# A change to a kernel

A Trainium2 kernel in Tile. Each change is traced through the code before it is run; then its result is given, and at the end why.

## The inputs

From the reference program:

~~~python
kernel_name = 'mk_macaron_d1_jaxref_r8_c379bd'
_drawn_inputs = setup_inputs
def setup_inputs(seed: int=0):
    np.random.seed(seed)
    _w = jnp.asarray
    def _L0_attn_setup():
        import jax, jax.numpy as jnp
        import numpy as np
        import math
        DIM = 128
        NUM_HEADS = 16
        HEAD_DIM = DIM // NUM_HEADS
        MAX_BIAS = 8.0
        SCALE = HEAD_DIM ** (-0.5)
        def _alibi_slopes(n):
            def pow2(n):
                start = 2.0 ** (-2.0 ** (-(math.log2(n) - 3)))
                return [start * start ** i for i in range(n)]
            if math.log2(n).is_integer():
                return pow2(n)
            c = 2 ** math.floor(math.log2(n))
            return pow2(c) + _alibi_slopes(2 * c)[0::2][:n - c]
        def _rotate_half(t):
            t1, t2 = jnp.split(t, 2, axis=-1)
            return jnp.concatenate([-t2, t1], axis=-1)
        key = jax.random.key(seed)
        k1, k2, k3, k4 = jax.random.split(key, 4)
        B, N, C = (2, 256, DIM)
        x = jax.random.normal(k1, (B, N, C), dtype=jnp.float32)
        qkv_w = jax.random.normal(k2, (3 * C, C), dtype=jnp.float32) * C ** (-0.5)
        proj_w = jax.random.normal(k3, (C, C), dtype=jnp.float32) * C ** (-0.5)
        proj_b = jax.random.normal(k4, (C,), dtype=jnp.float32) * 0.01
        slopes = jnp.asarray(np.array(_alibi_slopes(NUM_HEADS), dtype=np.float32))
        return {'x': x, 'qkv_w': qkv_w, 'proj_w': proj_w, 'proj_b': proj_b, 'slopes': slopes}
    _L0_attn_in = _L0_attn_setup()
    def _L0_ffn_setup():
        import jax, jax.numpy as jnp
        import numpy as np
        D = 128
        F = 352
        E = 8
        TOP_K = 2
        key = jax.random.key(seed)
        ks = jax.random.split(key, 6)
        std = 0.02
        x = jax.random.normal(ks[0], (2, 256, D), dtype=jnp.float32)
        router_w = jax.random.normal(ks[1], (D, E), dtype=jnp.float32) * std
        w1 = jax.random.normal(ks[2], (E, D, F), dtype=jnp.float32) * std
        v1 = jax.random.normal(ks[3], (E, D, F), dtype=jnp.float32) * std
        w2 = jax.random.normal(ks[4], (E, F, D), dtype=jnp.float32) * std
        bias = jnp.zeros((D,), dtype=jnp.float32)
        return {'x': x, 'router_w': router_w, 'w1': w1, 'v1': v1, 'w2': w2, 'bias': bias}
    _L0_ffn_in = _L0_ffn_setup()
    _d = {'L0_attn_x': _L0_attn_in['x'], 'L0_attn_qkv_w': _L0_attn_in['qkv_w'], 'L0_attn_proj_w': _L0_attn_in['proj_w'], 'L0_attn_proj_b': _L0_attn_in['proj_b'], 'L0_attn_slopes': _L0_attn_in['slopes'], 'L0_ffn_router_w': _L0_ffn_in['router_w'], 'L0_ffn_w1': _L0_ffn_in['w1'], 'L0_ffn_v1': _L0_ffn_in['v1'], 'L0_ffn_w2': _L0_ffn_in['w2'], 'L0_ffn_bias': _L0_ffn_in['bias']}
    _x0 = _d['L0_attn_x']
    _d['L0_attn_x'] = jax.random.normal(jax.random.fold_in(jax.random.key(seed), 1), (8, 256, 128), dtype=_x0.dtype)
    del _x0
    return _d
def setup_inputs(seed=0):
    import zlib
    import numpy as np
    out = dict(_drawn_inputs(seed))
    spreads = {'L0_ffn_bias': (0.0, 0.1)}
    factors = {'L0_attn_proj_b': 5.756,
     'L0_ffn_router_w': 8.0,
     'L0_ffn_w1': 8.0,
     'L0_ffn_v1': 8.0,
     'L0_ffn_w2': 8.0}
    for name, (base, spread) in spreads.items():
        noise = np.random.default_rng([zlib.crc32(name.encode()), seed]).standard_normal(out[name].shape)
        drawn = base * np.exp(spread * noise) if base else spread * noise
        out[name] = jnp.asarray(drawn.astype(out[name].dtype))
    for name, factor in factors.items():
        out[name] = (out[name] * factor).astype(out[name].dtype)
    return out
~~~

## The kernel

This version passes the check below. Lines that stand in the diff are not repeated here, as marked.

~~~python
from contextlib import ExitStack
import concourse.bass as bass
import concourse.tile as tile
from concourse import mybir
from concourse.masks import make_identity
from concourse._compat import with_exitstack
F32 = mybir.dt.float32
I32 = mybir.dt.int32
AF = mybir.ActivationFunctionType
ALU = mybir.AluOpType
AX = mybir.AxisListType
P = 128
D = 128
E = 8
F = 352
NB, SEQ = 8, 256
NBLK = 4
TT = 4
TB = TT * P
H, HD = 16, 8
LN_EPS = 1e-5
C2 = 118
WW = 2 * F + 3 * D
REG = NB * SEQ + P
# ... lines 25 to 30 stand in the diff
    tc: tile.TileContext,
    x: bass.AP,
    qkv_wT: bass.AP,
    proj_wT: bass.AP,
    proj_b: bass.AP,
    slopes: bass.AP,
    router_w: bass.AP,
    w1: bass.AP,
    v1: bass.AP,
    w2: bass.AP,
    bias: bass.AP,
    rope: bass.AP,
    out: bass.AP,
):
    nc = tc.nc
    xf = x.rearrange("b (n p) d -> p (b n) d", p=P)
    of = out.rearrange("b (n p) d -> p (b n) d", p=P)
    const = ctx.enter_context(tc.tile_pool(name="const", bufs=1))
    res = ctx.enter_context(tc.tile_pool(name="res", bufs=1))
    work = ctx.enter_context(tc.tile_pool(name="work", bufs=2))
    PS = bass.MemoryType.PSUM
    ps_a = ctx.enter_context(tc.tile_pool(name="ps_a", bufs=4, space=PS))
    ps_b = ctx.enter_context(tc.tile_pool(name="ps_b", bufs=2, space=PS))
    ps_c = ctx.enter_context(tc.tile_pool(name="ps_c", bufs=2, space=PS))
    dram = ctx.enter_context(tc.tile_pool(name="dram", bufs=1, space=bass.MemoryType.DRAM))
    xs0 = []
    for b in range(NBLK):
        t = res.tile([P, TT, D], F32, tag=f"x0_{b}", name=f"x0_{b}")
        nc.sync.dma_start(t, xf[:, b * TT : (b + 1) * TT, :])
        xs0.append(t)
    rw = const.tile([P, E], F32, name="rw")
    nc.scalar.dma_start(rw, router_w)
    wall = const.tile([P, E, WW], F32, name="wall")
    hb = const.tile([P, D], F32, name="hb")
    pb = const.tile([P, D], F32, name="pb")
    sl = const.tile([P, H], F32, name="sl")
    nc.gpsimd.memset(wall[:, :, 2 * F + 2 * D :], 0.0)
    nc.scalar.dma_start(hb, bias.partition_broadcast(P))
    for e in range(E):
        nc.sync.dma_start(wall[:, e, 0:F], w1[e])
        nc.scalar.dma_start(wall[:, e, F : 2 * F], v1[e])
    for e in range(E):
        for c in range(3):
            n = min(C2, F - C2 * c)
            nc.sync.dma_start(
                wall[:n, e, 2 * F + c * D : 2 * F + (c + 1) * D], w2[e, C2 * c : C2 * c + n, :]
            )
    qkvT = const.tile([P, 3 * D], F32, name="qkvT")
    nc.sync.dma_start(qkvT, qkv_wT)
    pwT = const.tile([P, D], F32, name="pwT")
    nc.sync.dma_start(pwT, proj_wT)
    cs = const.tile([P, 2, 2, 2, HD], F32, name="cs")
    nc.sync.dma_start(cs, rope.rearrange("(n p) a b d -> p n a b d", p=P))
    nc.sync.dma_start(pb, proj_b.partition_broadcast(P))
# ... lines 85 to 92 stand in the diff
        out=tri, in_=tri, compare_op=ALU.is_gt, fill=0.0, base=0,
        pattern=[[1, E], [-1, E]], channel_multiplier=0,
    )
    before = const.tile([P, P], F32, name="before")
    nc.gpsimd.memset(before, 1.0)
    nc.gpsimd.affine_select(
        out=before, in_=before, compare_op=ALU.is_gt, fill=0.0, base=0,
        pattern=[[1, P]], channel_multiplier=-1,
    )
    ones = const.tile([P, P], F32, name="ones")
    nc.gpsimd.memset(ones, 1.0)
    def counting(shape, pattern, name):
        ci = const.tile(shape, I32, name=f"{name}_i")
        nc.gpsimd.iota(ci, pattern=pattern, base=0, channel_multiplier=0)
        cf = const.tile(shape, F32, name=name)
        nc.vector.tensor_copy(cf, ci)
        return cf
    regions = counting([P, E], [[REG, E]], "regions")
    steps128 = counting([P, E, 16], [[0, E], [P, 16]], "steps128")
    tiles = counting([P, NT, E], [[1, NT], [0, E]], "tiles")
    upto = const.tile([P, E, E], F32, name="upto")
    nc.gpsimd.memset(upto, 1.0)
    nc.gpsimd.affine_select(
        out=upto, in_=upto, compare_op=ALU.is_ge, fill=0.0, base=0,
        pattern=[[1, E], [-1, E]], channel_multiplier=0,
    )
    zeros = const.tile([P, D], F32, name="zeros")
    nc.gpsimd.memset(zeros, 0.0)
    hs = []
    for i in range(3):
# ... lines 123 to 133 stand in the diff
        nc.gpsimd.memset(t, 0.0)
        nc.gpsimd.memset(t[:, :, :, HD : HD + 1], 1.0)
        vpad.append(t)
    strip = SEQ + P
    alibi = const.tile([P, H, strip], F32, name="alibi")
# ... lines 139 to 145 stand in the diff
            nc.gpsimd.tensor_scalar(
                alibi[:, h, :], df, sl[:, h : h + 1], 8.0, ALU.mult, ALU.mult
            )
            yield
    def run(*gens):
# ... lines 151 to 180 stand in the diff
            self.xs = dram.tile([ROWS, D], F32, tag=f"xs{i}", name=f"xs{i}")
            self.ys = dram.tile([NT * P, D], F32, tag=f"ys{i}", name=f"ys{i}")
            self.pick = res.tile([P, NBLK, 2, TT, E], F32, tag="pick", name=f"pick{i}")
            self.row = res.tile([P, NBLK, 2, TT], I32, tag="row", name=f"row{i}")
            self.out_row = res.tile([P, NBLK, 2, TT], I32, tag="orow", name=f"orow{i}")
            apart(
                nc.scalar.dma_start(
                    self.xs[E * REG :, :].rearrange("(n p) d -> p n d", p=P),
                    zeros.unsqueeze(1).to_broadcast([P, SPARE, D]),
                ),
                f"xs{i}",
# ... lines 192 to 214 stand in the diff
        gt = work.tile(quad, F32, tag="r_gt", name=f"r_gt_{tag}")
# ... lines 216 to 232 stand in the diff
        upon = work.tile([P, TT + 1, E], F32, tag="r_upon", name=f"r_upon_{tag}", bufs=3)
        for t in range(TT):
            nc.vector.tensor_tensor(
                upon[:, t + 1], part.next if t == 0 else upon[:, t], pp[:, 1, t], ALU.add
            )
        row = work.tile(full, F32, tag="r_row", name=f"r_row_{tag}")
# ... lines 239 to 248 stand in the diff
            for t in range(TT):
                ins = nc.gpsimd.indirect_dma_start(
                    out=part.xs, in_=xn[:, t, :], in_offset=None,
# ... lines 252 to 262 stand in the diff
    def ffn_in(i, b):
        return dict(
# ... lines 265 to 279 stand in the diff
        nc.vector.tensor_copy(free, part.next)
        for e in range(E):
            r = nc.sync.value_load(free[0:1, e : e + 1], min_val=0, max_val=E * REG - P)
            apart(nc.sync.dma_start(part.xs[bass.ds(r, P), :], zeros), f"xs{i}")
        cnt = work.tile([P, E], F32, tag="t_cnt", name=f"t_cnt{i}")
        nc.vector.tensor_tensor(cnt, part.next, regions, ALU.subtract)
        more = work.tile([P, E, 16], F32, tag="t_more", name=f"t_more{i}", bufs=1)
        nc.vector.tensor_tensor(
            more, cnt.unsqueeze(2).to_broadcast([P, E, 16]), steps128, ALU.is_gt
        )
        nt = work.tile([P, E], F32, tag="t_nt", name=f"t_nt{i}")
        nc.vector.tensor_reduce(nt, more, AX.X, ALU.add)
        acc = work.tile([P, E, E], F32, tag="t_acc", name=f"t_acc{i}", bufs=1)
        nc.vector.tensor_tensor(
            acc, upto, nt.unsqueeze(1).to_broadcast([P, E, E]), ALU.mult
        )
        end = work.tile([P, E], F32, tag="t_end", name=f"t_end{i}")
        nc.vector.tensor_reduce(end, acc, AX.X, ALU.add)
        past = work.tile([P, NT, E], F32, tag="t_past", name=f"t_past{i}", bufs=1)
        wide = [P, NT, E]
        nc.vector.tensor_tensor(past, tiles, end.unsqueeze(1).to_broadcast(wide), ALU.is_ge)
        eid = work.tile([P, NT], F32, tag="t_eid", name=f"t_eid{i}")
        nc.vector.tensor_reduce(eid, past, AX.X, ALU.add)
        nc.vector.tensor_tensor(past, past, nt.unsqueeze(1).to_broadcast(wide), ALU.mult)
        first = work.tile([P, NT], F32, tag="t_first", name=f"t_first{i}")
        nc.vector.tensor_reduce(first, past, AX.X, ALU.add)
        nc.vector.tensor_tensor(first, tiles[:, :, 0], first, ALU.subtract)
        nc.vector.tensor_scalar(first, first, float(P), None, ALU.mult)
        table = work.tile([P, 2, NT], I32, tag="table", name=f"table{i}")
        nc.vector.scalar_tensor_tensor(
            table[:, 0], eid, float(REG), first, ALU.mult, ALU.add
        )
        nc.vector.tensor_scalar(table[:, 1], eid, float(E - 1), float(WW), ALU.min, ALU.mult)
        part.table = table
        move = work.tile([P, E], F32, tag="t_move", name=f"t_move{i}")
        nc.vector.tensor_tensor(move, end, nt, ALU.subtract)
        nc.vector.scalar_tensor_tensor(
            move, move, float(P), regions, ALU.mult, ALU.subtract
        )
        all_ = [P, NBLK * 2 * TT, E]
        pick = part.pick.rearrange("p b k t e -> p (b k t) e")
        nc.vector.tensor_tensor(pick, pick, move.unsqueeze(1).to_broadcast(all_), ALU.mult)
        by = work.tile([P, NBLK * 2 * TT], F32, tag="t_by", name=f"t_by{i}")
        nc.vector.tensor_reduce(by, pick, AX.X, ALU.add)
        nc.vector.tensor_tensor(
            part.out_row.rearrange("p b k t -> p (b k t)"),
            part.row.rearrange("p b k t -> p (b k t)"), by, ALU.add,
        )
    def ffn(part):
        i = part.i
        make_table(part)
        flat = wall.rearrange("p e w -> p (e w)")
        xts, hts, ws = {}, {}, {}
        def load(j):
            row = nc.sync.value_load(
                part.table[0:1, 0, j : j + 1], min_val=0, max_val=ROWS - P
            )
            xr = work.tile([P, D], F32, tag="xr", name=f"xr{i}_{j}", bufs=6)
            nc.sync.dma_start(xr, part.xs[bass.ds(row, P), :])
            return xr
        xrs = {j: load(j) for j in range(4)}
        def turn_x(j):
            pt = ps_b.tile([P, P], F32, tag="B", name=f"xT{i}_{j}")
            nc.tensor.transpose(pt, xrs.pop(j), ident)
            xts[j] = work.tile([P, P], F32, tag="xT", name=f"xTs{i}_{j}", bufs=3)
            nc.scalar.copy(xts[j], pt)
            ws[j] = nc.tensor.value_load(
                part.table[0:1, 1, j : j + 1], min_val=0, max_val=(E - 1) * WW
            )
        def hidden(j):
            xT = xts.pop(j)
            pg = ps_a.tile([P, F], F32, tag="A", name=f"g{i}_{j}")
            pv = ps_a.tile([P, F], F32, tag="A", name=f"v{i}_{j}")
            nc.tensor.matmul(pg, xT, flat[:, bass.ds(ws[j], F)], start=True, stop=True)
            nc.tensor.matmul(pv, xT, flat[:, bass.ds(ws[j] + F, F)], start=True, stop=True)
            gs = work.tile([P, F], F32, tag="wide", name=f"gs{i}_{j}", bufs=8)
            nc.scalar.activation(gs, pg, AF.Gelu)
            nc.vector.tensor_tensor(hs[j % 3][:, :F], gs, pv, ALU.mult)
        def turn_h(j):
            pt = ps_b.tile([P, 3, P], F32, tag="B", name=f"hT{i}_{j}")
            for c in range(3):
                nc.tensor.transpose(pt[:C2, c, :], hs[j % 3][:, c * C2 : (c + 1) * C2], ident)
            hts[j] = work.tile([P, 3, P], F32, tag="wide", name=f"hTs{i}_{j}", bufs=8)
            nc.vector.tensor_copy(hts[j][:C2], pt[:C2])
        def second(j):
            py = ps_c.tile([P, D], F32, tag="C", name=f"y{i}_{j}")
            for c in range(3):
                nc.tensor.matmul(
                    py, hts[j][:C2, c, :], flat[:C2, bass.ds(ws[j] + 2 * F + c * D, D)],
                    start=(c == 0), stop=(c == 2),
                )
            yo = work.tile([P, D], F32, tag="yo", name=f"yo{i}_{j}", bufs=4)
            nc.scalar.activation(yo, py, AF.Copy, scale=0.5)
            nc.sync.dma_start(part.ys[j * P : (j + 1) * P, :], yo)
        for j in range(NT + 3):
            if j + 4 < NT:
                xrs[j + 4] = load(j + 4)
            if j < NT:
                turn_x(j)
            if 0 <= j - 1 < NT:
                hidden(j - 1)
            if 0 <= j - 2 < NT:
                turn_h(j - 2)
            if 0 <= j - 3 < NT:
                second(j - 3)
# ... lines 385 to 391 stand in the diff
                nc.gpsimd.indirect_dma_start(
# ... lines 393 to 416 stand in the diff
        an[b] = res.tile([P, TB], F32, tag=f"xnT_{b}", name=f"anT_{b}")
# ... lines 418 to 557 stand in the diff
                pp[:, qb, :], oT[:, qb * P : (qb + 1) * P], pwT, start=True, stop=True
            )
# ... lines 560 to 613 stand in the diff
        run(ffn_sum(part1, b, ios2[b], y))
        nc.sync.dma_start(of[:, b * TT : (b + 1) * TT, :], y)
def _rope():
    import numpy as np
    inv = (1.0 / 10000.0 ** (np.arange(0, HD, 2, dtype=np.float32) / np.float32(HD))).astype(np.float32)
    fr = (np.arange(SEQ, dtype=np.float32)[:, None] * inv[None, :]).astype(np.float64)
    sin, cos = np.sin(fr), np.cos(fr)
    cos = np.concatenate([cos, cos], axis=1)
    sin = np.concatenate([-sin, sin], axis=1)
    scale = HD ** -0.5
    table = np.stack(
        [np.stack([cos * scale, cos], axis=1), np.stack([sin * scale, sin], axis=1)], axis=1
    )
    return np.ascontiguousarray(table.astype(np.float32))
def kernel(**inputs):
    import numpy as np
    import concourse.bacc as bacc
    from concourse.bass_utils import run_bass_kernel_spmd
    nc = bacc.Bacc("TRN2", target_bir_lowering=False, num_devices=1)
    given = {k: np.asarray(v) for k, v in inputs.items()}
    laid = {
        "x": given["L0_attn_x"],
        "qkv_wT": given["L0_attn_qkv_w"].T,
        "proj_wT": given["L0_attn_proj_w"].T,
        "proj_b": given["L0_attn_proj_b"],
        "slopes": given["L0_attn_slopes"],
        "router_w": given["L0_ffn_router_w"],
        "w1": given["L0_ffn_w1"],
        "v1": given["L0_ffn_v1"],
        "w2": given["L0_ffn_w2"],
        "bias": given["L0_ffn_bias"],
        "rope": _rope(),
    }
    arrays, args = {}, []
    for name, a in laid.items():
        a = np.ascontiguousarray(a)
        arrays[f"in_{name}_dram"] = a
        args.append(
            nc.dram_tensor(
                f"in_{name}_dram", a.shape, mybir.dt.from_np(a.dtype), kind="ExternalInput"
            ).ap()
        )
    args.append(nc.dram_tensor("out_0_dram", (NB, SEQ, D), F32, kind="ExternalOutput").ap())
    with tile.TileContext(nc) as tc:
        tile_macaron(tc, *args)
    r = run_bass_kernel_spmd(nc, [arrays], core_ids=[0])
    return r.results[0]["out_0_dram"]
~~~

## The check

Each version is built for the chip and then run in the instruction-level simulator with its race detector on. The run must end, and the outputs must be finite and agree with the reference within bounds. A version can fail by a data race, a semaphore race, a deadlock, NaN or inf, wrong values, a read of memory that it has not written, or a refusal by the build. The simulator fills memory that was never written with NaN and refuses most reads of bytes that still belong to an earlier tile. Tile gives a tile its slot at its first write; tiles of one tag take their slots in the order in which the code first writes them, while other ready work may be reordered; a deadlock over slots is found when the kernel is built.

## Change 1, to the kernel above

~~~diff
--- before.py
+++ after.py
@@ -25,6 +25,7 @@
 NT = (2 * NB * SEQ + E * (P - 1)) // P
 SPARE = NT - 2 * NB * SEQ // P
 ROWS = E * REG + SPARE * P
+HOP = 5
 @with_exitstack
 def tile_macaron(
     ctx: ExitStack,
@@ -85,8 +86,8 @@
     nc.sync.dma_start(sl, slopes.partition_broadcast(P))
     ident = const.tile([P, P], F32, name="ident")
     make_identity(nc, ident)
-    eps = const.tile([P, 1], F32, name="eps")
-    nc.vector.memset(eps, LN_EPS)
+    half = const.tile([P, TT], F32, name="half")
+    nc.vector.memset(half, -0.5)
     tri = const.tile([P, E, E], F32, name="tri")
     nc.gpsimd.memset(tri, 1.0)
     nc.gpsimd.affine_select(
@@ -123,11 +124,10 @@
         t = const.tile([P, 3 * C2], F32, tag=f"h{i}", name=f"h{i}")
         nc.gpsimd.memset(t[:, F:], 0.0)
         hs.append(t)
-    qkpad = []
-    for i in range(2):
-        t = const.tile([P, 2, H, 32], F32, tag=f"qkp{i}", name=f"qkp{i}")
-        nc.gpsimd.memset(t, 0.0)
-        qkpad.append(t)
+    mask = const.tile([P, 4], F32, name="mask")
+    nc.vector.tensor_reduce(
+        mask, ident.rearrange("p (i j d) -> p j i d", j=4, d=HD), AX.XY, ALU.add
+    )
     vpad = []
     for i in range(3):
         t = const.tile([P, 2, H, 32], F32, tag=f"vp{i}", name=f"vp{i}")
@@ -139,7 +139,7 @@
     def build_alibi():
         di = work.tile([P, strip], I32, tag="di", name="di", bufs=1)
         nc.gpsimd.iota(di, pattern=[[1, strip]], base=-P, channel_multiplier=-1)
-        df = work.tile([P, strip], F32, tag="df", name="df", bufs=1)
+        df = work.tile([P, 2 * SEQ], F32, tag="qkT", name="df")[:, :strip]
         nc.vector.tensor_copy(df, di)
         nc.vector.tensor_scalar(df, df, 0.0, None, ALU.min)
         for h in range(H):
@@ -151,30 +151,35 @@
         for g in gens:
             for _ in g:
                 pass
-    def ln_stats(xt, tag):
+    def ln_stats(xt, tag, eng):
         st = work.tile([P, TT, 6], F32, tag="st", name=f"st_{tag}")
         mv = work.tile([P, TT, 2], F32, tag="mv", name=f"mv_{tag}", bufs=4)
         for t in range(TT):
             nc.vector.bn_stats(st[:, t, :], xt[:, t, :])
+        for t in range(TT):
             nc.vector.bn_aggr(mv[:, t, :], st[:, t, :])
         rs = work.tile([P, TT], F32, tag="rs", name=f"rs_{tag}", bufs=4)
-        nc.scalar.activation(rs, mv[:, :, 1], AF.Sqrt, bias=eps)
+        nt = work.tile([P, 2, TT], F32, tag="nt", name=f"nt_{tag}", bufs=4)
+        eng.tensor_scalar(nt[:, 0], mv[:, :, 1], LN_EPS, None, ALU.add)
+        nc.gpsimd.tensor_tensor(rs, nt[:, 0], half, ALU.pow)
+        eng.tensor_tensor(nt[:, 1], rs, rs, ALU.mult)
+        eng.tensor_tensor(nt[:, 0], nt[:, 0], nt[:, 1], ALU.mult)
+        eng.tensor_scalar(nt[:, 0], nt[:, 0], -0.5, 1.5, ALU.mult, ALU.add)
+        eng.tensor_tensor(rs, rs, nt[:, 0], ALU.mult)
         return mv, rs
-    def ln_apply(xt, stats, xn, xnT, tag):
+    def ln_apply(xt, stats, xn, xnT, tag, eng):
         mv, rs = stats
-        nc.vector.reciprocal(rs, rs)
-        for t in range(TT):
-            nc.vector.tensor_scalar(
+        for t in range(TT):
+            eng.tensor_scalar(
                 xn[:, t, :], xt[:, t, :], mv[:, t, 0:1], rs[:, t : t + 1],
                 ALU.subtract, ALU.mult,
             )
-        yield
+        yield HOP
         pt = ps_b.tile([P, TB], F32, tag="B", name=f"lnT_{tag}")
         for t in range(TT):
             nc.tensor.transpose(pt[:, t * P : (t + 1) * P], xn[:, t, :], ident)
-        yield
         nc.scalar.copy(xnT, pt)
-        yield
+        yield HOP
     class Part:
         def __init__(self, i):
             self.i = i
@@ -192,23 +197,22 @@
             )
             self.next = regions
             self.table = None
-    def route(part, b, xn, xnT, io, tag):
+    def route(part, b, xn, xnT, io, tag, eng):
         pl = ps_c.tile([P, TT, E], F32, tag="C", name=f"rl_{tag}")
         for t in range(TT):
             nc.tensor.matmul(pl[:, t, :], xnT[:, t * P : (t + 1) * P], rw, start=True, stop=True)
-        yield
         mx = work.tile([P, TT], F32, tag="r_mx", name=f"r_mx_{tag}")
         sc = work.tile([P, TT, E], F32, tag="r_sc", name=f"r_sc_{tag}")
         sm = work.tile([P, TT], F32, tag="r_sm", name=f"r_sm_{tag}")
         full = [P, TT, E]
         nc.vector.tensor_reduce(mx, pl, AX.X, ALU.max)
         nc.vector.tensor_tensor(sc, pl, mx.unsqueeze(2).to_broadcast(full), ALU.subtract)
+        yield 2
         nc.scalar.activation(sc, sc, AF.Exp)
-        yield
+        yield 2
         nc.vector.tensor_reduce(sm, sc, AX.X, ALU.add)
         nc.vector.reciprocal(sm, sm)
-        nc.vector.tensor_tensor(sc, sc, sm.unsqueeze(2).to_broadcast(full), ALU.mult)
-        yield
+        eng.tensor_tensor(sc, sc, sm.unsqueeze(2).to_broadcast(full), ALU.mult)
         quad = [P, TT, E, E]
         other = sc.unsqueeze(2).to_broadcast(quad)
         own = sc.unsqueeze(3).to_broadcast(quad)
@@ -216,17 +220,17 @@
         eq = work.tile(quad, F32, tag="r_eq", name=f"r_eq_{tag}")
         nc.vector.tensor_tensor(gt, other, own, ALU.is_gt)
         nc.vector.tensor_tensor(eq, other, own, ALU.is_equal)
-        nc.vector.tensor_tensor(eq, eq, tri.unsqueeze(1).to_broadcast(quad), ALU.mult)
-        yield
-        nc.vector.tensor_tensor(gt, gt, eq, ALU.add)
+        eng.tensor_tensor(eq, eq, tri.unsqueeze(1).to_broadcast(quad), ALU.mult)
+        eng.tensor_tensor(gt, gt, eq, ALU.add)
+        yield HOP
         rank = work.tile(full, F32, tag="r_rank", name=f"r_rank_{tag}")
         nc.vector.tensor_reduce(rank, gt, AX.X, ALU.add)
         both = work.tile(full, F32, tag="r_both", name=f"r_both_{tag}")
         nc.vector.tensor_scalar(both, rank, 1.5, None, ALU.is_lt)
         pick = part.pick[:, b]
         for k in range(2):
-            nc.vector.tensor_scalar(pick[:, k], rank, float(k), None, ALU.is_equal)
-        yield
+            eng.tensor_scalar(pick[:, k], rank, float(k), None, ALU.is_equal)
+        yield HOP
         pp = ps_c.tile([P, 2, TT, E], F32, tag="C", name=f"rp_{tag}")
         nc.tensor.matmul(pp[:, 0], before, both, start=True, stop=True)
         nc.tensor.matmul(pp[:, 1], ones, both, start=True, stop=True)
@@ -239,10 +243,10 @@
         nc.vector.tensor_tensor(row[:, 0], pp[:, 0, 0], part.next, ALU.add)
         nc.vector.tensor_tensor(row[:, 1:], pp[:, 0, 1:], upon[:, 1:TT], ALU.add)
         part.next = upon[:, TT]
-        yield
         prod = work.tile([P, 2, TT, E], F32, tag="r_prod", name=f"r_prod_{tag}")
         pair = [P, 2, TT, E]
-        nc.vector.tensor_tensor(prod, pick, row.unsqueeze(1).to_broadcast(pair), ALU.mult)
+        eng.tensor_tensor(prod, pick, row.unsqueeze(1).to_broadcast(pair), ALU.mult)
+        yield HOP
         with nc.allow_low_precision("whole numbers below 2**24"):
             nc.vector.tensor_reduce(part.row[:, b], prod, AX.X, ALU.add)
         for k in range(2):
@@ -252,11 +256,11 @@
                     out_offset=bass.IndirectOffsetOnAxis(ap=part.row[:, b, k, t : t + 1], axis=0),
                 )
                 apart(ins, f"xs{part.i}")
-        yield
         prod = work.tile([P, 2, TT, E], F32, tag="r_prod", name=f"r_prodw_{tag}")
-        nc.vector.tensor_tensor(prod, pick, sc.unsqueeze(1).to_broadcast(pair), ALU.mult)
+        eng.tensor_tensor(prod, pick, sc.unsqueeze(1).to_broadcast(pair), ALU.mult)
+        yield HOP
         nc.vector.tensor_reduce(io["wt"], prod, AX.X, ALU.add)
-        yield
+        yield 1
     def apart(ins, group):
         tc.declare_no_dep(ins.ins, group=group, reason="rows of their own")
         tc.add_to_no_dep_group(group, ins.ins)
@@ -265,15 +269,15 @@
             wt=res.tile([P, 2, TT], F32, tag=f"wt_{b}", name=f"wt{i}_{b}"),
             xb=res.tile([P, TT, D], F32, tag=f"xb_{b}", name=f"xb{i}_{b}"),
         )
-    def ffn_prep(part, b, xt, stats, io):
+    def ffn_prep(part, b, xt, stats, io, eng):
         i = part.i
         nc.gpsimd.tensor_tensor(
             io["xb"], xt, hb.unsqueeze(1).to_broadcast([P, TT, D]), ALU.add
         )
         xn = res.tile([P, TT, D], F32, tag=f"xn_{b}", name=f"xn{i}_{b}")
-        xnT = work.tile([P, TB], F32, tag="et", name=f"xnT{i}_{b}", bufs=8)
-        yield from ln_apply(xt, stats, xn, xnT, f"f{i}_{b}")
-        yield from route(part, b, xn, xnT, io, f"f{i}_{b}")
+        xnT = work.tile([P, TB], F32, tag="xnT", name=f"xnT{i}_{b}")
+        yield from ln_apply(xt, stats, xn, xnT, f"f{i}_{b}", eng)
+        yield from route(part, b, xn, xnT, io, f"f{i}_{b}", eng)
     def make_table(part):
         i = part.i
         free = work.tile([P, E], I32, tag="t_free", name=f"t_free{i}")
@@ -385,7 +389,7 @@
     def ffn_sum(part, b, io, to):
         i = part.i
         yg = [
-            work.tile([P, TT, D], F32, tag="et", name=f"yg{i}_{b}_{k}", bufs=8) for k in range(2)
+            work.tile([P, TT, D], F32, tag="yg", name=f"yg{i}_{b}_{k}") for k in range(2)
         ]
         for t in range(TT):
             for k in range(2):
@@ -393,24 +397,23 @@
                     out=yg[k][:, t, :], out_offset=None, in_=part.ys,
                     in_offset=bass.IndirectOffsetOnAxis(ap=part.out_row[:, b, k, t : t + 1], axis=0),
                 )
-        yield
+        yield 4 * HOP
         for t in range(TT):
             for k in range(2):
                 nc.vector.scalar_tensor_tensor(
                     to[:, t, :], yg[k][:, t, :], io["wt"][:, k, t : t + 1],
                     io["xb"][:, t, :] if k == 0 else to[:, t, :], ALU.mult, ALU.add,
                 )
-            if t % 2:
-                yield
+            yield 1
     ios = [ffn_in(0, b) for b in range(NBLK)]
     nc.vector.tensor_scalar(hb, hb, 0.5, None, ALU.mult)
     part0 = Part(0)
     for b in range(NBLK):
-        run(ffn_prep(part0, b, xs0[b], ln_stats(xs0[b], f"f0_{b}"), ios[b]))
+        run(ffn_prep(part0, b, xs0[b], ln_stats(xs0[b], f"f0_{b}", nc.vector), ios[b], nc.vector))
     ffn(part0)
     run(build_alibi())
     x1b, an = {}, {}
-    def post1(b):
+    def post1(b, eng):
         x1 = work.tile([P, TT, D], F32, tag="x1", name=f"x1_{b}")
         yield from ffn_sum(part0, b, ios[b], x1)
         x1b[b] = res.tile([P, TT, D], F32, tag=f"xb_{b}", name=f"x1b_{b}")
@@ -418,140 +421,119 @@
         nc.gpsimd.tensor_tensor(
             x1b[b], x1, pb.unsqueeze(1).to_broadcast([P, TT, D]), ALU.add
         )
-        st = ln_stats(x1, f"a_{b}")
-        yield
-        xn = work.tile([P, TT, D], F32, tag="et", name=f"an_{b}", bufs=8)
-        yield from ln_apply(x1, st, xn, an[b], f"a_{b}")
+        st = ln_stats(x1, f"a_{b}", eng)
+        xn = work.tile([P, TT, D], F32, tag="an", name=f"an_{b}", bufs=1)
+        yield from ln_apply(x1, st, xn, an[b], f"a_{b}", eng)
     seqs = {}
     def att_prep(s):
         blk, off = s // 2, (s % 2) * SEQ
         qT = work.tile([P, 4, SEQ], F32, tag="qT", name=f"qT_{s}")
-        kT = work.tile([P, 4, SEQ], F32, tag="kT", name=f"kT_{s}")
+        qkT = work.tile([P, 2, SEQ], F32, tag="qkT", name=f"qkT_{s}")
         vs = vpad[s % 3]
-        seqs[s] = (qT, kT, vs)
+        seqs[s] = (qT, qkT, vs)
         pads = []
         for t in range(2):
             pq = ps_c.tile([P, 3 * D], F32, tag="C", name=f"qkv_{s}_{t}")
             nc.tensor.matmul(
                 pq, an[blk][:, off + t * P : off + (t + 1) * P], qkvT, start=True, stop=True
             )
-            yield
             nc.scalar.copy(
                 vs[:, t, :, 0:HD], pq[:, 2 * D :].rearrange("p (h d) -> p h d", d=HD)
             )
-            qk = pq[:, : 2 * D].rearrange("p (a h d) -> p a h d", a=2, d=HD)
+            qk = work.tile([P, 2, H, HD], F32, tag="qk", name=f"qk_{s}_{t}")
+            nc.scalar.copy(qk, pq[:, : 2 * D].rearrange("p (a h d) -> p a h d", a=2, d=HD))
             t1 = work.tile([P, 2, H, HD], F32, tag="t1", name=f"t1_{s}_{t}")
             t2 = work.tile([P, 2, H, HD], F32, tag="t2", name=f"t2_{s}_{t}")
             def tab(i, d0, d1):
                 return cs[:, t, i, :, d0:d1].unsqueeze(2).to_broadcast([P, 2, H, d1 - d0])
             h2 = HD // 2
-            nc.vector.tensor_tensor(t1, qk, tab(0, 0, HD), ALU.mult)
-            nc.vector.tensor_tensor(t2[:, :, :, 0:h2], qk[:, :, :, h2:HD], tab(1, 0, h2), ALU.mult)
-            nc.vector.tensor_tensor(t2[:, :, :, h2:HD], qk[:, :, :, 0:h2], tab(1, h2, HD), ALU.mult)
-            pad = qkpad[t]
-            nc.gpsimd.tensor_tensor(pad[:, :, :, 0:HD], t1, t2, ALU.add)
-            pads.append(pad)
-            yield
-        for a, dst in ((0, qT), (1, kT)):
-            for g2 in range(2):
-                pt = ps_b.tile([P, 2, SEQ], F32, tag="B", name=f"qkT_{s}_{a}_{g2}")
-                for gi in range(2):
-                    g = g2 * 2 + gi
-                    for t in range(2):
-                        nc.tensor.transpose(
-                            pt[:, gi, t * P : (t + 1) * P],
-                            pads[t][:, a, g * 4 : (g + 1) * 4, :].rearrange("p h d -> p (h d)"),
-                            ident,
-                        )
-                if g2 == 0:
-                    nc.scalar.copy(dst[:, 0:2, :], pt)
-                else:
-                    nc.vector.tensor_copy(dst[:, 2:4, :], pt)
-                yield
-    def scores(s, g, st):
-        qT, kT, _ = seqs[s]
-        ps = [
-            ps_a.tile([P, 2, SEQ], F32, tag="A", name=f"s_{s}_{g}_{j}") for j in range(4)
-        ]
-        for qb in range(2):
-            for j in range(4):
-                r = slice(32 * j, 32 * j + HD)
+            nc.gpsimd.tensor_tensor(t1, qk, tab(0, 0, HD), ALU.mult)
+            nc.gpsimd.tensor_tensor(t2[:, :, :, 0:h2], qk[:, :, :, h2:HD], tab(1, 0, h2), ALU.mult)
+            nc.gpsimd.tensor_tensor(t2[:, :, :, h2:HD], qk[:, :, :, 0:h2], tab(1, h2, HD), ALU.mult)
+            nc.gpsimd.tensor_tensor(t1, t1, t2, ALU.add)
+            pads.append(t1)
+            yield HOP
+        pt = ps_b.tile([P, 2, SEQ], F32, tag="B", name=f"qkT_{s}")
+        for a in range(2):
+            for t in range(2):
+                nc.tensor.transpose(
+                    pt[:, a, t * P : (t + 1) * P],
+                    pads[t][:, a].rearrange("p h d -> p (h d)"), ident,
+                )
+        nc.scalar.copy(qkT, pt)
+        for j in range(4):
+            nc.gpsimd.tensor_scalar(qT[:, j, :], qkT[:, 0, :], mask[:, j : j + 1], None, ALU.mult)
+        yield HOP
+    sb = [ps_a.tile([P, 2, SEQ], F32, tag="A", name=f"s_{i}") for i in range(4)]
+    def scores(s, j, qb):
+        qT, qkT, _ = seqs[s]
+        for i in range(4):
+            r = slice(32 * i, 32 * i + 32)
+            nc.tensor.matmul(
+                sb[i][:, qb, :], qT[r, j, qb * P : (qb + 1) * P], qkT[r, 1, :],
+                start=True, stop=True,
+            )
+    def exps(j, qb, es, least):
+        for i in range(4):
+            h = 4 * i + j
+            nc.vector.tensor_tensor_reduce(
+                out=es[i][:, qb, :], in0=sb[i][:, qb, :],
+                in1=alibi[:, h, P * (1 - qb) : P * (1 - qb) + SEQ],
+                scale=-1.0, scalar=3.0e38, op0=ALU.add, op1=ALU.min,
+                accum_out=least[:, qb, h : h + 1],
+            )
+            nc.scalar.activation(
+                es[i][:, qb, :], es[i][:, qb, :], AF.Exp,
+                bias=least[:, qb, h : h + 1], scale=-1.0,
+            )
+    def turn(s, j, i, es):
+        pt = ps_b.tile([P, 2, SEQ], F32, tag="B", name=f"eT_{s}_{j}_{i}")
+        for kc in range(2):
+            for qb in range(2):
+                nc.tensor.transpose(
+                    pt[:, kc, qb * P : (qb + 1) * P], es[i][:, qb, kc * P : (kc + 1) * P], ident
+                )
+        et = work.tile([P, 2, SEQ], F32, tag="et", name=f"et_{s}_{j}_{i}", bufs=8)
+        if i % 2:
+            nc.scalar.copy(et, pt)
+        else:
+            nc.vector.tensor_copy(et, pt)
+        return et
+    def values(s, j, ets):
+        vs = seqs[s][2]
+        po = ps_c.tile([P, SEQ], F32, tag="C", name=f"o_{s}_{j}")
+        for kc in range(2):
+            for i in range(4):
                 nc.tensor.matmul(
-                    ps[j][:, qb, :], qT[r, g, qb * P : (qb + 1) * P], kT[r, g, :],
-                    start=True, stop=True,
-                )
-        es = []
-        for j in range(4):
-            h = 4 * g + j
-            ex = work.tile([P, 2, SEQ], F32, tag="wide", name=f"ex_{s}_{h}", bufs=8)
-            for qb in range(2):
-                nc.vector.tensor_tensor_reduce(
-                    out=ex[:, qb, :], in0=ps[j][:, qb, :], in1=alibi[:, h, P * (1 - qb) : P * (1 - qb) + SEQ],
-                    scale=-1.0, scalar=3.0e38, op0=ALU.add, op1=ALU.min,
-                    accum_out=st["least"][:, qb, h : h + 1],
-                )
-                nc.scalar.activation(
-                    ex[:, qb, :], ex[:, qb, :], AF.Exp,
-                    bias=st["least"][:, qb, h : h + 1], scale=-1.0,
-                )
-            es.append(ex)
-        return es
-    def turn(s, g, es):
-        ets = []
-        for j in range(4):
-            pt = ps_b.tile([P, 2, SEQ], F32, tag="B", name=f"eT_{s}_{g}_{j}")
-            for kc in range(2):
-                for qb in range(2):
-                    nc.tensor.transpose(
-                        pt[:, kc, qb * P : (qb + 1) * P],
-                        es[j][:, qb, kc * P : (kc + 1) * P], ident,
-                    )
-            et = work.tile([P, 2, SEQ], F32, tag="et", name=f"et_{s}_{g}_{j}", bufs=8)
-            if j % 2:
-                nc.scalar.copy(et, pt)
-            else:
-                nc.vector.tensor_copy(et, pt)
-            ets.append(et)
-        return ets
-    def values(s, g, ets):
-        _, _, vs = seqs[s]
-        po = ps_c.tile([P, SEQ], F32, tag="C", name=f"o_{s}_{g}")
-        for kc in range(2):
-            for j in range(4):
-                nc.tensor.matmul(
-                    po[32 * j : 32 * (j + 1), :], vs[:, kc, 4 * g + j, :], ets[j][:, kc, :],
+                    po[32 * i : 32 * (i + 1), :], vs[:, kc, 4 * i + j, :], ets[i][:, kc, :],
                     start=(kc == 0), stop=(kc == 1),
                 )
-        oT = work.tile([P, SEQ], F32, tag="og", name=f"og_{s}_{g}")
+        oT = work.tile([P, SEQ], F32, tag="og", name=f"og_{s}_{j}")
         nc.scalar.copy(oT, po)
         return oT
-    def normalize(s, g, oT, st):
-        if g == 0:
-            st["o"] = work.tile([P, 2, D], F32, tag="o", name=f"os_{s}")
-        pt = ps_b.tile([P, 2, 4, 32], F32, tag="B", name=f"ogT_{s}_{g}")
+    def normalize(s, j, oT, o):
+        pt = ps_b.tile([P, 2, 4, 32], F32, tag="B", name=f"ogT_{s}_{j}")
         for qb in range(2):
             nc.tensor.transpose(
-                pt[:, qb, :, :].rearrange("p j d -> p (j d)"), oT[:, qb * P : (qb + 1) * P], ident
-            )
-        rs = work.tile([P, 2, 4], F32, tag="ars", name=f"ars_{s}_{g}")
+                pt[:, qb, :, :].rearrange("p i d -> p (i d)"), oT[:, qb * P : (qb + 1) * P], ident
+            )
+        rs = work.tile([P, 2, 4], F32, tag="ars", name=f"ars_{s}_{j}")
         nc.vector.reciprocal(rs, pt[:, :, :, HD])
-        w = 4 * HD
         nc.vector.tensor_tensor(
-            st["o"][:, :, g * w : (g + 1) * w].rearrange("p q (j d) -> p q j d", d=HD),
+            o.rearrange("p q (i j d) -> p q i j d", j=4, d=HD)[:, :, :, j, :],
             pt[:, :, :, 0:HD], rs.unsqueeze(3).to_broadcast([P, 2, 4, HD]), ALU.mult,
         )
     x2 = {}
-    def att_post(s, st):
+    def att_post(s, o):
         blk, t0 = s // 2, (s % 2) * 2
         if t0 == 0:
             x2[blk] = res.tile([P, TT, D], F32, tag=f"x0_{blk}", name=f"x2_{blk}")
-        o = st["o"]
         pt = ps_b.tile([P, SEQ], F32, tag="B", name=f"oT_{s}")
         for qb in range(2):
             nc.tensor.transpose(pt[:, qb * P : (qb + 1) * P], o[:, qb, :], ident)
         oT = work.tile([P, SEQ], F32, tag="oT", name=f"oTs_{s}")
         nc.scalar.copy(oT, pt)
-        yield
+        yield HOP
         pp = ps_c.tile([P, 2, D], F32, tag="C", name=f"pr_{s}")
         for qb in range(2):
             nc.tensor.matmul(
@@ -560,54 +542,88 @@
         nc.vector.tensor_tensor(
             x2[blk][:, t0 : t0 + 2, :], pp, x1b[blk][:, t0 : t0 + 2, :], ALU.add
         )
-        yield
+        yield 1
     ios2, part1 = [], Part(1)
-    def block_post(b):
-        st = ln_stats(x2[b], f"f1_{b}")
+    def block_post(b, eng):
+        st = ln_stats(x2[b], f"f1_{b}", eng)
         ios2.append(ffn_in(1, b))
-        yield
-        yield from ffn_prep(part1, b, x2[b], st, ios2[b])
-    posts = [post1(b) for b in range(NBLK)]
-    run(posts[0], att_prep(0))
-    side = posts[1:]
-    def advance(n):
+        yield HOP
+        yield from ffn_prep(part1, b, x2[b], st, ios2[b], eng)
+    def after(s, o):
+        yield from att_post(s, o)
+        if s % 2 == 1:
+            b = s // 2
+            yield from block_post(b, nc.gpsimd if b + 1 < NBLK else nc.vector)
+    side, now = [], 0
+    def add(gen, first=False):
+        entry = [gen, now]
+        side.insert(0 if first else len(side), entry)
+        return entry
+    def point(n=1):
+        nonlocal now
         for _ in range(n):
-            while side and next(side[0], "end") == "end":
-                side.pop(0)
-            if not side:
-                return
-    steps = [(s, g) for s in range(NB) for g in range(4)]
-    st, turned, summed, es = {}, {}, {}, {}
-    for n in range(len(steps) + 3):
-        nxt = None
-        if n < len(steps):
-            s, g = steps[n]
-            if g == 0:
-                st[s] = dict(least=work.tile([P, 2, H], F32, tag="least", name=f"least_{s}"))
-                if s + 1 < NB:
-                    run(posts[(s + 1) // 2])
-                    nxt = att_prep(s + 1)
-                    side.insert(0, nxt)
-            es[n] = scores(s, g, st[s])
-        if n - 3 in summed:
-            s, g = steps[n - 3]
-            normalize(s, g, summed.pop(n - 3), st[s])
-            if g == 3:
-                side.append(att_post(s, st[s]))
-                if s % 2 == 1:
-                    side.append(block_post(s // 2))
-        if n - 2 in turned:
-            s, g = steps[n - 2]
-            summed[n - 2] = values(s, g, turned.pop(n - 2))
-        if n - 1 in es:
-            s, g = steps[n - 1]
-            turned[n - 1] = turn(s, g, es.pop(n - 1))
-        advance(4)
-        if n < len(steps) and steps[n][1] == 3 and steps[n][0] + 1 < NB:
-            run(prep)
-        if nxt is not None:
-            prep = nxt
-    run(*side)
+            now += 1
+            for entry in side:
+                if entry[1] <= now:
+                    w = next(entry[0], None)
+                    if w is None:
+                        side.remove(entry)
+                    else:
+                        entry[1] = now + w
+                    break
+    def finish(entry):
+        if entry in side:
+            run(entry[0])
+            side.remove(entry)
+    run(post1(0, nc.vector), att_prep(0))
+    steps = [(s, j) for s in range(NB) for j in range(4)]
+    ENG = mybir.EngineType
+    os, ets, summed, es = {}, {}, {}, {}
+    prep = post = None
+    with tc.manual_schedule(engines={ENG.PE, ENG.DVE, ENG.Activation}):
+        for n in range(len(steps) + 3):
+            live = n < len(steps)
+            if live:
+                s, j = steps[n]
+                if j == 0:
+                    if prep is not None:
+                        finish(prep)
+                    least = work.tile([P, 2, H], F32, tag="least", name=f"least_{s}")
+                    os[s] = work.tile([P, 2, D], F32, tag="o", name=f"os_{s}", bufs=3)
+                    if s + 1 < NB:
+                        if s % 2 == 1:
+                            finish(post)
+                        elif s + 2 < NB:
+                            post = add(post1(s // 2 + 1, nc.gpsimd))
+                        prep = add(att_prep(s + 1), first=True)
+                es[n] = [
+                    work.tile([P, 2, SEQ], F32, tag="wide", name=f"ex_{s}_{4 * i + j}", bufs=8)
+                    for i in range(4)
+                ]
+            new = []
+            for qb in range(2):
+                if live:
+                    scores(s, j, qb)
+                    exps(j, qb, es[n], least)
+                point()
+                if n - 1 in es:
+                    for i in (2 * qb, 2 * qb + 1):
+                        new.append(turn(*steps[n - 1], i, es[n - 1]))
+                        point()
+                if qb == 0 and n - 2 in ets:
+                    summed[n - 2] = values(*steps[n - 2], ets.pop(n - 2))
+                    point()
+            if n - 3 in summed:
+                ds, dj = steps[n - 3]
+                normalize(ds, dj, summed.pop(n - 3), os[ds])
+                if dj == 3:
+                    add(after(ds, os[ds]))
+            point()
+            if new:
+                ets[n - 1] = new
+                es.pop(n - 1)
+        while side:
+            point()
     ffn(part1)
     for b in range(NBLK):
         y = work.tile([P, TT, D], F32, tag="x1", name=f"y_{b}")
~~~

### Trace

1. Hunks in order.
   - `HOP = 5` is added. `eps` becomes `half` [P,4] = -0.5.
   - `qkpad` is replaced by `mask` [P,4]. `df` moves to tag "qkT".
   - `ln_stats` and `ln_apply` take `eng` and use pow plus one refinement; new tag "nt".
   - `route` takes `eng`, and its yields carry numbers. "xnT", "yg" and "an" leave tag "et".
   - `att_prep` keeps one transposed `qkT` and a masked `qT`.
   - `sb` holds all four "A" banks. Heads become 4i+j in `scores`, `exps`, `turn`, `values` and `normalize`.
   - A timed side list and `tc.manual_schedule` over PE, DVE and Activation replace `advance`.

2. Normalization. `nt[:, 0]` = var+eps, `rs` = that to the power `half`, then `nt[:, 1]` = rs², `nt[:, 0]` = x·rs², then -0.5·that+1.5, then rs times it. This is a correct inverse-root step, and the old `reciprocal` is gone with the Sqrt. `half` is written by `nc.vector.memset` before use, and shapes are [P,4] throughout. All operands are in SBUF, so the Pool form touches no PSUM. Whether Pool's tensor_tensor takes pow is something the Trainium skill does not say.

3. Does any `eng=nc.gpsimd` call read PSUM? `sc`, `gt`, `eq`, `pick`, `prod` and `xn` are all work or res tiles. The reads of `pl` and `pp` stay on `nc.vector`. In `att_prep` the Pool multiplies read `qk`, which `nc.scalar.copy` filled from `pq`. The Trainium skill's PSUM page bars GpSimd from PSUM, and no new line breaks that.

4. Mask. `ident.rearrange("p (i j d) -> p j i d", j=4, d=HD)` has i=4. Reducing i and d gives mask[p,j] = 1 when (p//8)%4 == j. Partition 8 gives j=1 and partition 32 gives j=0. `ident` is made before it.

5. Scores. The transpose of `pads[t][:, a]` puts head h, feature d at partition 8h+d. Rows 32i..32i+31 hold heads 4i..4i+3, and `qT[r, j]` keeps only head 4i+j, so the other k rows meet zeros. For i=2, j=3 that is head 11 at partitions 88..95, with mask column 3 because 88//8 = 11 and 11%4 = 3. `h = 4 * i + j` picks the same `alibi`, `vs` and `least` column.

6. Output order. `values` writes quadrant i with 32 columns of `vs[:, kc, 4 * i + j, :]`, column 8 being the sum of ones. `normalize` writes `(i j d)` at j, so head 4i+j lands at 8(4i+j). The interleaved kc loop opens four groups in one bank, but in different quadrants. The Trainium skill's PSUM page clears bits per bank and quadrant, so no partial sum is lost.

7. Banks. `sb` takes 4, B 2, C 2, making 8. Each `sb[i]` is 2·256·4 = 2048 bytes. Can the qb=1 matmul collide with DVE's read of the qb=0 half? Both name the same tile, and Tile serializes a same-bank pair of two engines. `start=True` clears bits, not data, so the first half survives. Row tile i writes only `sb[i]`, so different row tiles never share a bank.

8. Slots in fixed engine order: it is enough that each tag has a free slot at first write in program order.
   - "wide" 8: step n writes four while es[n-1] holds four, and es[n-2] was fully turned in step n-1.
   - "et" 8: four of ets[n-2] plus two new ones exist when `values` frees four.
   - "og" 2: `values(n-2)` writes while og[n-3] waits for `normalize` in the same step.
   - "t1" 2: t=0 and t=1, both read by the transposes before the next prep.
   - "qT" and "qkT" 2: sequence s in use, s+1 being filled.
   - B and C: each chunk writes, evacuates and only then yields. In `route`, `pl` is consumed before `yield 2` and `pp` before the `HOP` after `prod`.

9. Does the side list fall behind? A middle step has 4+3+1 = 8 points, so 64 per two sequences. Demand with ending calls is 8 for preps, 8 for `post1`, 3 for an even `after` and 13 for an odd one, about 32. `after(s)` reads `os[s]` in its first chunk within a few points, so "o" with 3 slots holds. Successive block posts start 64 points apart, the last two about 55; with about 46 to 55 points of waiting each, they barely meet. mv, rs and nt have 4 slots.

10. Ends. At n=0, `run(post1(0,...), att_prep(0))` has filled sequence 0, `prep` is None, and `post1(1)` and `att_prep(1)` are added. At s=1, `finish(post)` completes `an[1]` before `att_prep(2)`. At s=5, `post1(3)` is finished before `att_prep(6)`. At s=6 no post is added, and s=7 calls neither. n=32 turns es[31], n=33 sums it, n=34 normalizes it. `while side: point()` advances `now`, so every wait expires. Every generator reaching `point` yields a number; the bare `yield` of `build_alibi` goes through `run`, so none is mistaken for an end.

11. Reused storage. `vpad[(s+1) % 3]` last served s-2, whose values ended at step 4(s-2)+5, before 4s. `x1b[b]` is read by both `att_post` calls before `block_post(b)` writes the new `xb`. "an" with one slot is read before `finish(post)` lets another post start. `df` is [P,512] cut to 384 columns, all written by the copy.

12. Space per partition. Removed: qkpad 8192, kT 8192, df 1536, total 17920. Added: xnT 4096, yg 4096, an 2048, qkT 4096, qk 2048, one more o 1024, and about 160 for nt and mask, total about 17570. The sum falls slightly.

13. Names. The work tile and the PSUM tile in `att_prep` are both called `qkT_{s}`. They lie in different pools. No printed line says names must differ, so this stays an unproved risk.

14. Weighing. No fault follows from the lines. The riskiest new access is the fixed-order overwrite of `sb[i][:, qb, :]` at the next step. It is closed because `exps` reads it earlier in program order and the tile's dependencies are tracked. What remains is builder acceptance of pow, the shared name and the manual region. The forecast is a pass.

Verdict before the run: it passes the check (chance of passing: 79 in 100).

### Result

The version passed the check. It also gave the right result on a Trainium2 chip.

## Why change 1 passed

A near version read memory that it had not written, or went out of bounds:

~~~text
RuntimeError: Attempt to read data for sbuf tensor x2_0_3289 (id: 463) accessed memory that's potentially conflicting with
  - x0_0_75 (line 59, id: 6)
~~~

From that version to this one:

~~~diff
--- before.py
+++ after.py
@@ -550,4 +550,9 @@
         yield HOP
         yield from ffn_prep(part1, b, x2[b], st, ios2[b], eng)
+    def after(s, o):
+        yield from att_post(s, o)
+        if s % 2 == 1:
+            b = s // 2
+            yield from block_post(b, nc.gpsimd if b + 1 < NBLK else nc.vector)
     side, now = [], 0
     def add(gen, first=False):
@@ -575,5 +580,5 @@
     ENG = mybir.EngineType
     os, ets, summed, es = {}, {}, {}, {}
-    prep, posts = None, {b: add(post1(b, nc.gpsimd)) for b in range(1, NBLK)}
+    prep = post = None
     with tc.manual_schedule(engines={ENG.PE, ENG.DVE, ENG.Activation}):
         for n in range(len(steps) + 3):
@@ -587,6 +592,8 @@
                     os[s] = work.tile([P, 2, D], F32, tag="o", name=f"os_{s}", bufs=3)
                     if s + 1 < NB:
-                        if (s + 1) % 2 == 0:
-                            finish(posts[(s + 1) // 2])
+                        if s % 2 == 1:
+                            finish(post)
+                        elif s + 2 < NB:
+                            post = add(post1(s // 2 + 1, nc.gpsimd))
                         prep = add(att_prep(s + 1), first=True)
                 es[n] = [
@@ -611,8 +618,5 @@
                 normalize(ds, dj, summed.pop(n - 3), os[ds])
                 if dj == 3:
-                    add(att_post(ds, os[ds]))
-                    if ds % 2 == 1:
-                        b = ds // 2
-                        add(block_post(b, nc.gpsimd if b + 1 < NBLK else nc.vector))
+                    add(after(ds, os[ds]))
             point()
             if new:
~~~

The place most easily broken is the order of `att_post` and `block_post`. The odd sequence's `att_post` writes `x2[blk][:, t0 : t0 + 2, :]` with t0 = 2 only after `yield HOP`. `block_post` opens with `ln_stats(x2[b], ...)`, whose `bn_stats` reads all four t. In `after`, `yield from att_post(s, o)` must run out before `yield from block_post(...)` starts, so the code itself fixes write before read.

The near version added both as separate entries. `point` runs the first entry with `entry[1] <= now`. Once `att_post` had stepped once and was waiting five points, `block_post` was ready and was traced first. Tile can only make a read wait for writes traced before it. `x2_0` takes the tag of `x0_0`, so its unwritten half still belonged to that tile, and the message names exactly these two. That the reader was a `bn_stats` on t = 2 or 3 is likely; the message does not name the instruction.

The even half is safe: `after(0, ...)` is added at n = 6 and `after(1, ...)` at n = 10, 32 points later, against three calls needed.

The same diff also starts one `post1` at a time. The near version had three interleaved ones; it was built and ran up to this read, so they did not deadlock over the single "an" slot.

The trace in hindsight. The forecast was right, but no step asked who writes `x2[b]` before `ln_stats` reads it. Step 9 counts the calls of `after`, and step 11 states that `x1b[b]` is read "by both `att_post` calls before `block_post(b)`" without quoting the `yield from` that makes it so. Step 14 picked `sb[i][:, qb, :]` as riskiest, whereas the near version broke on `x2`. The counts hold: 8 points a step, 32 calls against 64 points, 46 points of waiting, 17920 bytes removed. The result settles the doubts left in steps 2, 13 and 14: pow on Pool, the name `qkT_{s}` used twice, and the manual region were accepted.

To carry over. When generators are interleaved by a timed list, check for each tile passed between two of them that the writer's last chunk is traced before the reader's first. Look for one generator chaining both with `yield from`, a `finish` that runs the writer out before the reader is added, or a count of points that guarantees the order.
